# A change to a kernel

A Trainium2 kernel in raw Bass. Each change is traced through the code before it is run; then its result is given, and at the end why.

## The inputs

From the reference program:

~~~python
kernel_name = 'mk_gnn_preln_d1_gnn_r64_586c95'
~~~

The reference program's inputs, by name, type and shape:

~~~text
x: float32 [100000, 160]
src: int32 [25000]
dst: int32 [25000]
edge_attr_3: float32 [25000, 3]
edge_attr_64: float32 [25000, 64]
L0_gnn_W_skip0: float32 [64, 96]
L0_gnn_W_skip1: float32 [32, 32]
L0_gnn_W_nl0: float32 [64, 64]
L0_gnn_W_nl1: float32 [32, 32]
L0_gnn_W_fc1: float32 [64, 64]
L0_gnn_W_fc2: float32 [64, 224]
L0_gnn_W_out_s: float32 [96, 96]
L0_gnn_W_out_v: float32 [128, 32]
~~~

## The kernel

This version passes the check below. Parts that the changes do not touch are left out, as marked.

~~~python
from contextlib import ExitStack
import concourse.bass as bass
from concourse import mybir
ALU = mybir.AluOpType
ACT = mybir.ActivationFunctionType
F32 = mybir.dt.float32
F16 = mybir.dt.float16
BF16 = mybir.dt.bfloat16
I32 = mybir.dt.int32
AX_X = mybir.AxisListType.X
P = 128
EPS = 1e-5
def gnn_layer(nc, x, src, dst, edge_vec, edge_feat_t, w_skip0, w_skip1, w_nl0, w_nl1,
              w_fc1, w_fc2, w_out_s, w_out_v, out):
    N, F = x.shape
    S = w_skip0.shape[0]
    V = w_skip1.shape[0]
    SG = w_skip0.shape[1]
    W = w_fc2.shape[1]
    Z = SG + 3 * V
    assert (S, V, F, SG, W) == (64, 32, 160, 96, 224)
    ET, NT = src.shape
    GE = 4
    NG = NT // GE
    EF = w_fc1.shape[0]
    assert NT % GE == 0 and NT % 8 == 0
    G = 8
    MN = P * G
    NM = -(-N // MN)
    LAST_P = (N - (NM - 1) * MN) // G
    assert N % G == 0
    BPM = G // 2
    NB = NM * BPM
    CAP = P
    MW = 200
    LOCAL, NODE = Z, Z + 1
    TP = 2 * P + 3 * V
    CORE = GE * 64
    TS = 256
    messages = nc.dram_tensor("messages", (1 + ET * NT, MW), F32).ap()
    with ExitStack() as ctx:
        def sb(name, shape, dt=F32):
            return ctx.enter_context(nc.sbuf_tensor(name, shape, dt))
        def sem(name):
            return ctx.enter_context(nc.semaphore(name))
# ... lines 46 to 51 left out
        iota_slot = sb("iota_slot", [P, CAP], F16)
# ... lines 53 to 64 left out
        row_no = sb("row_no", [ET, 1])
        vec = sb("vec", [ET, NT, 3])
        vec_sq = sb("vec_sq", [ET, NT, 3])
        vec_d2 = sb("vec_d2", [ET, NT])
        vec_r = sb("vec_r", [ET, NT])
        half_nt = sb("half_nt", [ET, NT])
        hat = sb("hat", [ET, NT, 4])
        slots_i = sb("slots_i", [CAP, NB], I32)
        tab_row = sb("tab_row", [CAP, NB])
# ... lines 74 to 81 left out
        wo_a = sb("wo_a", [P, V + SG])
        wo_b = sb("wo_b", [P, SG + 3 * V])
        wo_c = sb("wo_c", [3 * V, 3 * V])
        BR = 8
        bin_hot = sb("bin_hot", [ET, BR, NB], BF16)
        rank_junk = sb("rank_junk", [ET, 2, NB], BF16)
        rank = sb("rank", [ET, BR])
        off_slot = sb("off_slot", [ET, GE, CAP])
        slot_t = sb("slot_t", [ET, GE, CAP], BF16)
        slot_r = sb("slot_r", [ET, GE, CAP], BF16)
        D = 4
        msg = sb("msg", [ET, 2, GE, V + MW])
        hu = sb("hu", [ET, GE, 3, V])
        zeros_w = sb("zeros_w", [ET, P])
        row0 = sb("row0", [1, MW])
        with ExitStack() as msg_ctx:
            def sb_msg(name, shape, dt=F32):
                return msg_ctx.enter_context(nc.sbuf_tensor(name, shape, dt))
            dst_g = sb_msg("dst_g", [ET, D, GE], I32)
# ... lines 101 to 118 left out
        RC = 10
        NC = NT // RC
        CREDIT = 2 * RC
        again = sb("again", [ET, 2, RC, MW])
        rel = sb("rel", [ET, 2, RC])
        macro_base = sb("macro_base", [ET, 1])
        iota_key = sb("iota_key", [ET, MN])
        key_hot = sb("key_hot", [ET, 2, MN])
        U = 4
        RP = 1
        xb = sb("xb", [P, U, G, F])
        n_stat = sb("n_stat", [P, U, G, 6])
        n_sum = sb("n_sum", [P, U, 5, G])
        n_rstd = sb("n_rstd", [P, U, G])
        n_bias = sb("n_bias", [P, U, G])
        nn = sb("nn", [P, 2, 2, F, 4])
        slot_m = sb("slot_m", [P, U, BPM], I32)
        mg = sb("mg", [P, U, BPM, MW])
        hot = sb("hot", [P, 2, BPM, 2 * P])
# ... lines 138 to 142 left out
        s_w = sem("s_w")
        s_clr = sem("s_clr")
        s_const = sem("s_const")
        s_pc = sem("s_pc")
        s_dc = sem("s_dc")
        s_tab = sem("s_tab")
        s_r = sem("s_r")
        s_wready = sem("s_wready")
        s_row0 = sem("s_row0")
        s_held = sem("s_held")
        b_hot = sem("b_hot")
        b_pre = sem("b_pre")
        b_rank = sem("b_rank")
        b_off = sem("b_off")
        b_slot = sem("b_slot")
        b_row = sem("b_row")
        b_const = sem("b_const")
        b_tab = sem("b_tab")
# ... lines 161 to 207 left out
                self.mul = sem(f"{name}_mul")
                self.res = [sem(f"{name}_res{h}") for h in range(2)]
                self.st = [sem(f"{name}_st{u}") for u in range(U)]
        main = Nodes("n")
        redo = Nodes("r")
        r_iota = sem("r_iota")
        r_key = sem("r_key")
# ... lines 215 to 218 left out
        weight_loads = [(wfc2[0:EF, :], w_fc2), (wfc2[EF:2 * EF, :], w_fc2)]
# ... lines 220 to 236 left out
        def wait(eng, s, value):
            if not (isinstance(value, int) and value <= 0):
                eng.wait_ge(s, value)
        def earlier(q, b, depth, per):
            return q // depth * per if isinstance(q, int) else (q - b) * (per // depth)
        def edge_tiles(eng, body):
            def round_b(q):
                for k in range(BR):
                    body(q * BR + k, k)
            round_b(0)
            with eng.Fori(1, NT // BR - 1) as q:
                round_b(q)
            round_b(NT // BR - 1)
        def tile_exists(t):
            return not isinstance(t, int) or 0 <= t < NT
        def groups(eng, body):
            loops = (NG - 3 - D) // D
            for q in range(D):
                body(q, q % D)
            with eng.Fori(0, loops) as r:
                for b in range(D):
                    body(D * r + (D + b), b)
            for q in range(D * (loops + 1), NG + 3):
                body(q, q % D)
        def within(q):
            return not isinstance(q, int) or 0 <= q < NG
        def chunks(eng, body):
            with eng.Fori(0, NC // 2) as r:
                body(2 * r, 0)
                body(2 * r + 1, 1)
        def macros(eng, body):
            full = (NM - 4 - U) // U
            for i in range(U):
                body(i, i % U)
            with eng.Fori(0, full) as r:
                for u in range(U):
                    body(U * r + (U + u), u)
            for i in range(U + U * full, NM):
                body(i, i % U)
        def macro_exists(i):
            return not isinstance(i, int) or 0 <= i < NM
        with ExitStack() as psum_ctx:
            def ps(name, shape, dt=F32):
                return psum_ctx.enter_context(nc.psum_tensor(name, shape, dt))
# ... lines 281 to 298 left out
            def _(sp):
# ... lines 300 to 303 left out
                for to, of in weight_loads:
                    sp.dma_start(to, of).then_inc(s_w, 16)
                sp.dma_start(messages[0:1, :], row0[:, :]).then_inc(s_row0, 16)
                def store_msgs(p, b):
                    sp.wait_ge(e_fix, p + 1)
                    rows = messages[bass.ds(p * (GE * ET) + 1, GE * ET), :]
                    sp.dma_start(rows.rearrange("(t p) c -> p t c", p=ET), msg[:, b, :, V:V + MW]).then_inc(e_st[b], 16)
                def load_f(q, c):
                    wait(sp, e_h1, q - 1)
                    sp.dma_start(ef[:, c, :], edge_feat_t[bass.ds(q * (2 * EF), 2 * EF), :]).then_inc(e_f[c], 16)
                load_f(0, 0)
                def round_e(q, b):
                    if within(q + 1):
                        load_f(q + 1, 1 - b % 2)
                    if within(q - 3):
                        store_msgs(q - 3, 1 - b % 2)
                groups(sp, round_e)
                def nodes(n, every):
                    def load_x(i, u):
                        rows = x[bass.ds(i * MN, MN), :].rearrange("(p g) f -> p g f", g=G)
                        sp.dma_start(xb[:, u, :, :], rows).then_inc(n.x[u], 16)
                    def load_last(u):
                        rows = x[(NM - 1) * MN:N, :].rearrange("(p g) f -> p g f", g=G)
                        sp.dma_start(xb[0:LAST_P, u, :, :], rows).then_inc(n.x[u], 16)
                    def store_o(i, u):
                        sp.wait_ge(n.res[0], i + 1)
                        sp.wait_ge(n.res[1], i + 1)
                        if isinstance(i, int) and i == NM - 1:
                            rows = out[(NM - 1) * MN:N, :].rearrange("(p g) f -> p g f", g=G)
                            sp.dma_start(rows, ob[0:LAST_P, u, :, :]).then_inc(n.st[u], 16)
                        else:
                            rows = out[bass.ds(i * MN, MN), :].rearrange("(p g) f -> p g f", g=G)
                            sp.dma_start(rows, ob[:, u, :, :]).then_inc(n.st[u], 16)
                    load_x(0, 0)
                    load_x(1, 1)
                    load_x(2, 2)
                    def round_n(i, u):
                        if macro_exists(i - 1):
                            store_o(i - 1, (u + 3) % U)
                        if isinstance(i, int) and i + 3 == NM - 1:
                            load_last((u + 3) % U)
                        elif macro_exists(i + 3):
                            load_x(i + 3, (u + 3) % U)
                        if every:
                            def chunk(k, b):
                                sp.wait_ge(r_used, RC * (i * NC + k - 1) + CREDIT)
                                rows = messages[bass.ds(k * (RC * ET) + 1, RC * ET), :]
                                sp.dma_start(again[:, b, :, :], rows.rearrange("(t p) c -> p t c", p=ET)
                                             ).then_inc(r_m[b], 16)
                            chunks(sp, chunk)
                    macros(sp, round_n)
                    store_o(NM - 1, (NM - 1) % U)
                    for u in range(U):
                        sp.wait_ge(n.st[u], 16 * len(range(u, NM, U)))
                nodes(main, False)
                sp.wait_ge(b_fin, 1)
                with sp.If(sp.value_load(most_i[0:1, 0:1]) > CAP):
                    nodes(redo, True)
            @block.gpsimd
            def _(pool):
                pool.memset(neg_half[:], -0.5).then_inc(s_const, 1)
                pool.memset(half_nt[:], -0.5).then_inc(s_const, 1)
                pool.memset(ident[:], 0.0).then_inc(s_pc, 1)
                pool.memset(tri_before[:], 0.0).then_inc(s_pc, 1)
                pool.memset(tri_rest[:], 0.0).then_inc(s_pc, 1)
                pool.iota(iota_i[:], pattern=[[1, 512]], base=0, channel_multiplier=0).then_inc(s_const, 1)
                pool.iota(row_i[:], pattern=[[1, 1]], base=1, channel_multiplier=1).then_inc(s_const, 1)
                pool.wait_ge(s_pc, 3)
                pool.affine_select(out=ident[:], in_=ident[:], compare_op=ALU.not_equal, fill=1.0, base=0,
                                   pattern=[[-1, P]], channel_multiplier=1).then_inc(s_const, 1)
                pool.affine_select(out=tri_before[:], in_=tri_before[:], compare_op=ALU.is_ge, fill=1.0, base=0,
                                   pattern=[[-1, ET]], channel_multiplier=1).then_inc(s_const, 1)
                pool.affine_select(out=tri_rest[:], in_=tri_rest[:], compare_op=ALU.is_gt, fill=1.0, base=0,
                                   pattern=[[1, ET]], channel_multiplier=-1).then_inc(s_const, 1)
                def tile_b(t, k):
                    wait(pool, b_tab, t - GE + 1)
                    pool.wait_ge(b_rank, t + 1)
                    pool.sem_inc(s_held, 1)
                    pool.tensor_scalar(slot_r[:, k % GE, :], iota_slot[0:ET, :], rank[:, k:k + 1], row_no[:, 0:1],
                                       ALU.is_equal, ALU.mult).then_inc(b_row, 1)
                pool.wait_ge(b_const, 1)
                edge_tiles(pool, tile_b)
                pool.wait_ge(s_tab, 1)
                pool.tensor_tensor(vec_r[:], vec_d2[:], half_nt[:], ALU.pow).then_inc(s_r, 1)
                def gathers(q, b):
                    wait(pool, e_norm, q - D + 1)
                    pool.tensor_copy(dst_g[:, b, :], dst_i[:, bass.ds(q * GE, GE)]).then_inc(e_idx, 1)
                    pool.wait_ge(e_idx, q + 1)
                    pool.sem_inc(s_held, 1)
                    for t in range(GE):
                        pool.indirect_dma_start(xg[:, b, t, :], None, x[:, :],
                                                bass.IndirectOffsetOnAxis(ap=dst_g[:, b, t:t + 1], axis=0)
                                                ).then_inc(e_x[b], 16)
                def scales(q, b):
                    pool.wait_ge(e_var, q + 1)
                    pool.tensor_tensor(e_rstd[:, b, :], e_sum[:, b, 4, :], neg_half[0:ET, 0:GE], ALU.pow).then_inc(e_pw, 1)
                    pool.wait_ge(e_pw, q + 1)
                    pool.tensor_tensor(e_bias[:, b, :], e_sum[:, b, 2, :], e_rstd[:, b, :], ALU.mult).then_inc(e_ln, 1)
                pool.wait_ge(s_in, 48)
                for q in range(3):
                    gathers(q, q)
                scales(0, 0)
                scales(1, 1)
                def round_e(q, b):
                    if within(q + 3):
                        gathers(q + 3, (b + 3) % D)
                    if within(q + 2):
                        scales(q + 2, (b + 2) % D)
                    if within(q - 1):
                        p = q - 1
                        h = hat[:, bass.ds(p * GE, GE), :]
                        pool.wait_ge(e_t1, p + 1)
                        wait(pool, e_tp, p)
                        pool.tensor_tensor(cr_a[:, :, 0:2, :], w4xv[:, :, 1:3, :],
                                           h[:, :, 2:4].unsqueeze(3).to_broadcast((ET, GE, 2, V)), ALU.mult)
                        pool.tensor_tensor(cr_a[:, :, 2, :], w4xv[:, :, 0, :],
                                           h[:, :, 1:2].to_broadcast((ET, GE, V)), ALU.mult).then_inc(e_gp, 1)
                groups(pool, round_e)
                def nodes(n, every):
                    def fetch(i, u):
                        wait(pool, n.z, 2 * (i - U) + 2)
                        pool.tensor_copy(slot_m[:, u, :], slots_i[:, bass.ds(i * BPM, BPM)]).then_inc(n.idx, 1)
                        pool.wait_ge(n.idx, i + 1)
                        pool.sem_inc(s_held, 1)
                        for k in range(BPM):
                            pool.indirect_dma_start(mg[:, u, k, :], None, messages[:, :],
                                                    bass.IndirectOffsetOnAxis(ap=slot_m[:, u, k:k + 1], axis=0)
                                                    ).then_inc(n.g[u], 16)
                    def ln_n(i, u):
                        pool.wait_ge(n.var, i + 1)
                        pool.tensor_tensor(n_rstd[:, u, :], n_sum[:, u, 4, :], neg_half[:, :], ALU.pow).then_inc(n.pw, 1)
                        pool.wait_ge(n.pw, i + 1)
                        pool.tensor_tensor(n_bias[:, u, :], n_sum[:, u, 2, :], n_rstd[:, u, :], ALU.mult).then_inc(n.ln, 1)
                    if not every:
                        fetch(0, 0)
                        fetch(1, 1)
                    ln_n(0, 0)
                    ln_n(1, 1)
                    def residual(i, u):
                        pool.wait_ge(n.mul, 2 * i + 1)
                        pool.tensor_tensor(ob[:, u, 0:RP, :], ob[:, u, 0:RP, :], xb[:, u, 0:RP, :], ALU.add).then_inc(n.res[0], 1)
                    def round_n(i, u):
                        if macro_exists(i - 1):
                            residual(i - 1, (u + 3) % U)
                        if macro_exists(i + 2):
                            if not every:
                                fetch(i + 2, (u + 2) % U)
                            ln_n(i + 2, (u + 2) % U)
                    macros(pool, round_n)
                    residual(NM - 1, (NM - 1) % U)
                pool.wait_ge(b_fin, 1)
                pool.wait_ge(s_row0, 16)
                pool.wait_ge(e_st[0], 16 * (NG // 2))
                pool.wait_ge(e_st[1], 16 * (NG // 2))
                nodes(main, False)
                pool.wait_ge(b_fin, 1)
                with pool.If(pool.value_load(most_i[0:1, 0:1]) > CAP):
                    pool.iota(iota_i[:], pattern=[[1, 4], [G, P]], base=0, channel_multiplier=0).then_inc(r_iota, 1)
                    nodes(redo, True)
            @block.vector
            def _(dve):
                steps = [0]
                def link(ins):
                    steps[0] += 1
                    ins.then_inc(s_dc, 1)
                    dve.wait_ge(s_dc, steps[0])
# ... lines 470 to 473 left out
                dve.memset(ones_bf[:], 1.0)
                dve.memset(zeros_bf[:], 0.0).then_inc(s_clr, 1)
                dve.wait_ge(s_in, 48)
                dve.wait_ge(s_const, 7)
                link(dve.tensor_tensor(vec_sq[:], vec[:], vec[:], ALU.mult))
                link(dve.tensor_tensor(vec_d2[:], vec_sq[:, :, 0], vec_sq[:, :, 1], ALU.add))
                dve.tensor_tensor(vec_d2[:], vec_d2[:], vec_sq[:, :, 2], ALU.add).then_inc(s_tab, 1)
                dve.tensor_copy(iota_bin[:], iota_i[:, 0:NB])
                dve.tensor_copy(iota_slot[:], iota_i[:, 0:CAP])
# ... lines 483 to 494 left out
                def bins_of(t, k):
                    wait(dve, b_tab, t - BR + 1)
                    dve.tensor_scalar(bin_hot[:, k, :], iota_bin[0:ET, :], bin_of[:, bass.ds(t, 1)], None,
                                      ALU.is_equal).then_inc(b_hot, 1)
                for t in range(4):
                    bins_of(t, t)
                def tile_b(t, k):
                    wait(dve, b_rank, t - 1)
                    dve.wait_ge(b_pre, t + 1)
                    dve.tensor_tensor_reduce(out=rank_junk[:, k % 2, :], in0=bin_hot[:, k, :], in1=p_cnt[k % 2], scale=1.0,
                                             scalar=0.0, op0=ALU.mult, op1=ALU.add,
                                             accum_out=rank[:, k:k + 1]).then_inc(b_rank, 1)
                    if tile_exists(t + 4):
                        bins_of(t + 4, (k + 4) % BR)
                edge_tiles(dve, tile_b)
                dve.wait_ge(b_end, 1)
                dve.reduce_max(most[:], p_cnt[(NT - 1) % 2], AX_X).then_inc(b_most, 1)
                dve.wait_ge(b_most, 1)
                dve.tensor_copy(most_i[:], most[:])
                dve.wait_ge(b_lo, 1)
                dve.scalar_tensor_tensor(out=slots_i[:], in0=p_tile, scalar=float(ET), in1=tab_row[:],
                                         op0=ALU.mult, op1=ALU.add).then_inc(b_fin, 1)
                dve.wait_ge(s_r, 1)
                link(dve.tensor_tensor(hat[:, :, 0:3], vec[:], vec_r[:, :].unsqueeze(2).to_broadcast((ET, NT, 3)), ALU.mult))
                dve.tensor_copy(hat[:, :, 3], hat[:, :, 0]).then_inc(s_tab, 1)
                dve.wait_ge(s_tab, 2)
                dve.wait_ge(s_w, 16 * len(weight_loads))
                dve.tensor_scalar(wo_a[0:S, :], wo_a[0:S, :], 1.0 / 32.0, None, ALU.mult)
                dve.tensor_scalar(wo_a[S:2 * S, :], wo_a[S:2 * S, :], 3.0 ** 0.5 / 32.0, None, ALU.mult)
                dve.tensor_scalar(wo_b[:], wo_b[:], 1.0 / 32.0, None, ALU.mult)
                dve.tensor_scalar(wo_c[:], wo_c[:], 1.5 ** 0.5 / 32.0, None, ALU.mult).then_inc(s_wready, 1)
                def layer_norm(rows, stat, sums, chain, base, done, meanwhile=(None, None)):
                    for t in range(rows.shape[1]):
                        last = dve.bn_stats(stat[:, t, :], rows[:, t, :])
                    last.then_inc(chain, 1)
                    dve.wait_ge(chain, base + 1)
                    dve.tensor_tensor(sums[:, 0, :], stat[:, :, 1], stat[:, :, 4], ALU.subtract)
                    dve.tensor_tensor(sums[:, 1, :], stat[:, :, 2], stat[:, :, 5], ALU.add)
                    dve.tensor_tensor(sums[:, 2, :], stat[:, :, 1], stat[:, :, 4], ALU.add).then_inc(chain, 1)
                    if meanwhile[0]:
                        meanwhile[0]()
                    dve.wait_ge(chain, base + 2)
                    dve.tensor_tensor(sums[:, 3, :], sums[:, 0, :], sums[:, 0, :], ALU.mult)
                    dve.tensor_scalar(sums[:, 1, :], sums[:, 1, :], 1.0 / F, EPS, ALU.mult, ALU.add)
                    dve.tensor_scalar(sums[:, 2, :], sums[:, 2, :], -0.5, None, ALU.mult).then_inc(chain, 1)
                    if meanwhile[1]:
                        meanwhile[1]()
                    dve.wait_ge(chain, base + 3)
                    dve.scalar_tensor_tensor(out=sums[:, 4, :], in0=sums[:, 3, :], scalar=0.25,
                                             in1=sums[:, 1, :], op0=ALU.mult, op1=ALU.add).then_inc(done, 1)
                def stats_e(q, b):
                    dve.wait_ge(e_x[b], earlier(q, b, D, 64) + 64)
                    wait(dve, e_norm, q - D + 1)
                    layer_norm(xg[:, b, :, :], e_stat[:, b, :, :], e_sum[:, b, :, :], e_c, 3 * q, e_var)
# ... lines 549 to 581 left out
                def complete(p, c):
                    h3 = hat[:, bass.ds(p * GE, GE), 0:3].unsqueeze(3).to_broadcast((ET, GE, 3, V))
                    v = msg[:, c, :, V + SG:V + Z].rearrange("p t (i k) -> p t i k", i=3)
                    dve.wait_ge(e_msb, 2 * p + 2)
                    wait(dve, e_fix, p)
                    dve.tensor_tensor(hu[:], msg[:, c, :, 0:V].unsqueeze(2).to_broadcast((ET, GE, 3, V)), h3,
                                      ALU.mult).then_inc(e_c4, 1)
                    dve.tensor_copy(msg[:, c, :, V + LOCAL:V + NODE + 1], place_of[:, bass.ds(p * GE, GE), :])
                    dve.wait_ge(e_c4, p + 1)
                    dve.tensor_tensor(v, v, hu[:], ALU.add).then_inc(e_fix, 1)
                stats_e(0, 0)
                stats_e(1, 1)
                def round_e(q, b):
                    if within(q + 2):
                        stats_e(q + 2, (b + 2) % D)
                    if within(q - 3):
                        complete(q - 3, (b + 1) % 2)
                    if within(q - 1):
                        products(q - 1, (b + 1) % 2)
                groups(dve, round_e)
                def nodes(n, every):
                    def stats_n(i, u, meanwhile=(None, None)):
                        dve.wait_ge(n.x[u], earlier(i, u, U, 16) + 16)
                        wait(dve, n.norm, 2 * (i - U) + 2)
                        layer_norm(xb[:, u, :, :], n_stat[:, u, :, :], n_sum[:, u, :, :], n.c, 3 * i, n.var,
                                   meanwhile)
                    def hot_n(i, u, bins=range(BPM)):
                        if 0 in bins:
                            dve.wait_ge(n.g[u], earlier(i, u, U, 64) + 64)
                            wait(dve, n.z, 2 * (i - 2) + 2)
                        for k in bins:
                            last = dve.tensor_scalar(hot[:, u % 2, k, :], iota_local[:], mg[:, u, k, LOCAL:LOCAL + 1],
                                                     None, ALU.is_equal)
                        if BPM - 1 in bins:
                            last.then_inc(n.hot, 1)
                    def gate(i, u, h):
                        if h == 0:
                            wait(dve, n.st[u], earlier(i, u, U, 16))
                        dve.wait_ge(n.sg, 2 * i + h + 1)
                        z = q_z[h]
                        o = ob[:, u, 4 * h:4 * h + 4, :]
                        dve.tensor_tensor(o[:, :, 0:S], z[:, :, 0:S], sg[:, h, :, 0:S], ALU.mult)
                        dve.tensor_tensor(o[:, :, S:F].rearrange("p t (i k) -> p t i k", i=3),
                                          z[:, :, SG:Z].rearrange("p t (i k) -> p t i k", i=3),
                                          sg[:, h, :, S:SG].unsqueeze(2).to_broadcast((P, 4, 3, V)),
                                          ALU.mult).then_inc(n.mul, 1)
                    def residual(i, u):
                        dve.wait_ge(n.mul, 2 * i + 2)
                        dve.tensor_tensor(ob[:, u, RP:G, :], ob[:, u, RP:G, :], xb[:, u, RP:G, :], ALU.add).then_inc(n.res[1], 1)
                    def places(i):
                        def chunk(k, b):
# ... lines 633 to 638 left out
                            for t in range(RC):
                                m = c * RC + t
                                dve.wait_ge(r_used, m - 1 + CREDIT)
                                dve.tensor_scalar(key_hot[:, t % 2, :], iota_key[:], rel[:, b, t:t + 1], None,
                                                  ALU.is_equal).then_inc(n.hot, 1)
                        chunks(dve, chunk)
                        dve.tensor_scalar(macro_base[:], macro_base[:], float(MN), None, ALU.add).then_inc(r_base, 1)
                        dve.wait_ge(r_base, i + 1)
                    stats_n(0, 0)
                    stats_n(1, 1)
                    if not every:
                        hot_n(0, 0)
                    def round_n(i, u):
                        if macro_exists(i - 1):
                            gate(i - 1, (u + 3) % U, 1)
                            residual(i - 1, (u + 3) % U)
                        if macro_exists(i + 1) and not every:
                            hots = [lambda b=b: hot_n(i + 1, (u + 1) % U, b) for b in (range(0, 2), range(2, 4))]
                        else:
                            hots = [None, None]
                        if macro_exists(i + 2):
                            stats_n(i + 2, (u + 2) % U, hots)
                        else:
                            for h in hots:
                                if h:
                                    h()
                        if every:
                            places(i)
                        gate(i, u, 0)
                    macros(dve, round_n)
                    gate(NM - 1, (NM - 1) % U, 1)
                    residual(NM - 1, (NM - 1) % U)
                nodes(main, False)
                dve.wait_ge(b_fin, 1)
                with dve.If(dve.value_load(most_i[0:1, 0:1]) > CAP):
                    dve.wait_ge(r_iota, 1)
# ... lines 675 to 678 left out
                    nodes(redo, True)
            @block.scalar
            def _(act):
                act.wait_ge(b_const, 1)
                def slots_of(t, k):
                    act.activation(slot_t[:, k % GE, :], off_slot[:, k % GE, :], ACT.Relu,
                                   bias=tile_no[:, bass.ds(t, 1)], scale=neg_tile[:, bass.ds(t, 1)]).then_inc(b_slot, 1)
                def tile_b(t, k):
                    wait(act, b_tab, t - GE + 1)
                    wait(act, b_off, t)
                    act.wait_ge(b_rank, t + 1)
                    act.activation(off_slot[:, k % GE, :], iota_slot[0:ET, :], ACT.Abs, bias=rank[:, k:k + 1],
                                   scale=-1.0).then_inc(b_off, 1)
                    if tile_exists(t - 1):
                        slots_of(t - 1, (k - 1) % BR)
                edge_tiles(act, tile_b)
                act.wait_ge(b_off, NT)
                slots_of(NT - 1, (NT - 1) % BR)
                act.wait_ge(b_end, 1)
                act.activation(tab_row[:], p_row, ACT.Copy).then_inc(b_lo, 1)
                def norm_e(q, b, tiles):
                    act.wait_ge(e_ln, q + 1)
                    wait(act, e_t, q - 1)
                    for t in tiles:
                        last = act.activation(hn[:, b % 2, :, t], xg[:, b, t, :], ACT.Relu,
                                              bias=e_bias[:, b, t:t + 1], scale=e_rstd[:, b, t:t + 1])
                    if GE - 1 in tiles:
                        last.then_inc(e_norm, 1)
                norm_e(0, 0, range(GE))
                def round_e(q, b):
                    c = b % 2
                    def take(t):
                        p = q - 2
                        if within(p):
                            act.wait_ge(e_tt, GE * p + t + 1)
                            wait(act, e_m, GE * p + t - 1)
                            act.activation(tpt[:, t % 2, :], p_tt, ACT.Copy).then_inc(e_ttsb, 1)
                    def put(p, c, j):
                        if within(p):
                            act.wait_ge(e_m, GE * p + 2 * j + 2)
                            if j == 0:
                                wait(act, e_st[c], earlier(p, c, 2, 16))
                            act.activation(msg[:, c, 2 * j:2 * j + 2, 0:V + Z], p_m, ACT.Copy).then_inc(e_msb, 1)
                    if within(q):
                        act.wait_ge(e_t, q + 1)
                        wait(act, e_xs, q - 1)
                        act.activation(ht[:, c, :], p_t, ACT.Copy)
                        act.activation(hz[:, c, :], p_tz, ACT.Copy).then_inc(e_ht, 1)
                    put(q - 3, 1 - c, 1)
                    take(0)
                    if within(q):
                        act.wait_ge(e_h1, q + 1)
                        wait(act, e_w, q)
                        act.activation(hid[:], p_h, ACT.Relu).then_inc(e_hid, 1)
                    take(1)
                    if within(q + 1):
                        norm_e(q + 1, (b + 1) % D, range(0, 2))
                    take(2)
                    put(q - 2, c, 0)
                    if within(q + 1):
                        norm_e(q + 1, (b + 1) % D, range(2, 4))
                    take(3)
                    if within(q):
                        act.wait_ge(e_w, q + 1)
                        wait(act, e_tp, q - 1)
                        act.activation(w_sb[:, c, :, :], p_w, ACT.Copy).then_inc(e_wsb, 1)
                groups(act, round_e)
                def nodes(n, every):
                    def norm(i, u, h):
                        act.wait_ge(n.ln, i + 1)
                        wait(act, n.t, 2 * (i - 2) + h + 1)
                        for g in range(4 * h, 4 * h + 4):
                            last = act.activation(nn[:, u % 2, h, :, g % 4], xb[:, u, g, :], ACT.Relu,
                                                  bias=n_bias[:, u, g:g + 1], scale=n_rstd[:, u, g:g + 1])
                        last.then_inc(n.norm, 1)
                    def evacuate(i, h):
                        act.wait_ge(n.t, 2 * i + h + 1)
                        wait(act, n.z, 2 * i + h - 1)
                        act.activation(nt_a[:, h, :], q_t[h], ACT.Copy)
                        act.activation(nt_z[:, h, :], q_tz[h], ACT.Copy).then_inc(n.ht, 1)
                    def sigmoids(i, h):
                        act.wait_ge(n.z, 2 * i + h + 1)
                        wait(act, n.mul, 2 * i + h - 1)
                        act.activation(sg[:, h, :, :], q_z[h][:, :, 0:SG], ACT.Sigmoid).then_inc(n.sg, 1)
                    norm(0, 0, 0)
                    norm(0, 0, 1)
                    evacuate(0, 0)
                    def round_n(i, u):
                        if macro_exists(i - 1):
                            sigmoids(i - 1, 1)
                        evacuate(i, 1)
                        if macro_exists(i + 1):
                            norm(i + 1, (u + 1) % U, 0)
                        sigmoids(i, 0)
                        if macro_exists(i + 1):
                            evacuate(i + 1, 0)
                            norm(i + 1, (u + 1) % U, 1)
                    macros(act, round_n)
                    sigmoids(NM - 1, 1)
                nodes(main, False)
                act.wait_ge(b_fin, 1)
                with act.If(act.value_load(most_i[0:1, 0:1]) > CAP):
                    nodes(redo, True)
# ... lines 782 to 787 left out
                def count(k, tri, of):
                    return pe.matmul(p_cnt[k % 2], tri[:], bin_hot[:, of % BR, :], start=False, stop=False,
                                     skip_group_check=True)
                def table(t, k):
                    pe.wait_ge(b_slot, t + 1)
                    pe.wait_ge(b_row, t + 1)
                    for o, slot in ((p_tile, slot_t), (p_row, slot_r)):
                        last = pe.matmul(o, slot[:, k % GE, :], bin_hot[:, k, :], start=False, stop=False,
                                         skip_group_check=True)
                    last.then_inc(b_tab, 1)
# ... lines 798 to 801 left out
                def tile_b(t, k):
                    if tile_exists(t + 2):
                        pe.wait_ge(b_hot, t + 3)
                    pe.wait_ge(b_rank, t + 1)
                    count(k, tri_rest, k)
                    if tile_exists(t + 2):
                        count(k, ones_bf, k + 1)
                        count(k, tri_before, k + 2).then_inc(b_pre, 1)
                    if tile_exists(t - 2):
                        table(t - 2, (k - 2) % BR)
# ... lines 812 to 894 left out
                def nodes(n, every):
                    def turn(i, u, h):
                        pe.wait_ge(n.norm, 2 * i + h + 1)
                        wait(pe, n.ht, 2 * i + h - 1)
                        for t in range(4):
                            pe.transpose(q_t[h][:, t * P:(t + 1) * P], nn[:, u % 2, h, 0:P, t], ident[:])
                        pe.transpose(q_tz[h], nn[:, u % 2, h, P:F, :], ident[:]).then_inc(n.t, 1)
                    def skip(i, h):
                        z = q_z[h]
                        pe.wait_ge(n.ht, 2 * i + h + 1)
                        wait(pe, n.mul, 2 * i + h - 1)
                        for t in range(4):
                            pe.matmul(z[:, t, 0:F], nt_a[:, h, t * P:(t + 1) * P], wsk_a[:], start=(t % 2 == 0),
                                      stop=False, skip_group_check=True)
                        for j in range(2):
                            last = pe.matmul(z[:, 2 * j:2 * j + 2, F:Z], nt_z[:, h, :],
                                             wsk_z[:, 2 * V * j:2 * V * j + 2 * V],
                                             start=False, stop=every, skip_group_check=True)
                        return last
                    def add(i, u, h):
                        if h == 0:
                            pe.wait_ge(n.hot, i + 1)
                        for t in range(4):
                            g = 4 * h + t
                            last = pe.matmul(q_z[h][:, t, 0:Z], hot[:, u % 2, g // 2, (g % 2) * P:(g % 2) * P + P],
                                             mg[:, u, g // 2, 0:Z], start=False, stop=True, skip_group_check=True)
                        last.then_inc(n.z, 1)
                    def add_every(i):
                        def chunk(k, b):
                            for t in range(RC):
                                pe.wait_ge(n.hot, (i * NC + k) * RC + t + 1)
                                for g in range(G):
                                    last = pe.matmul(q_z[g // 4][:, g % 4, 0:Z], key_hot[:, t % 2, g * P:g * P + P],
                                                     again[:, b, t, 0:Z], start=False, stop=True, skip_group_check=True)
                                last.then_inc(r_used, 1)
                        chunks(pe, chunk)
                        for h in range(2):
                            pe.matmul(q_z[h][:, 0, 0:Z], zeros_w[:], again[:, 0, 0, 0:Z], start=False, stop=True,
                                      skip_group_check=True).then_inc(n.z, 1)
                    turn(0, 0, 0)
                    def round_n(i, u):
                        turn(i, u, 1)
                        skip(i, 0)
                        if not every:
                            add(i, u, 0)
                        if macro_exists(i + 1):
                            turn(i + 1, (u + 1) % U, 0)
                        skip(i, 1)
                        if every:
                            add_every(i)
                        else:
                            add(i, u, 1)
                    macros(pe, round_n)
# ... lines 948 to 952 left out
_WEIGHTS = ["W_skip0", "W_skip1", "W_nl0", "W_nl1", "W_fc1", "W_fc2", "W_out_s", "W_out_v"]
def _swap(a, rows, cols):
    import numpy as _np
    n = a.shape[0]
    v = a[:, 64:].reshape(n, rows, cols).transpose(0, 2, 1).reshape(n, rows * cols)
    return _np.ascontiguousarray(_np.concatenate([a[:, :64], v], axis=1))
# ... lines 959 to 973 left out
def kernel(**inputs):
# ... lines 975 to 979 left out
    args = [nc.dram_tensor(n, a.shape, _mybir.dt.from_np(a.dtype), kind="ExternalInput").ap()
            for n, a in arrays.items()]
    out = nc.dram_tensor("out_0_dram", arrays["x"].shape, _mybir.dt.float32, kind="ExternalOutput").ap()
# ... lines 983 to 986 left out
~~~

## The check

Each version is built for the chip and then run in the instruction-level simulator with its race detector on. The run must end, and the outputs must be finite and agree with the reference within bounds. A version can fail by a data race, a semaphore race, a deadlock, NaN or inf, wrong values, a read of memory that it has not written, or a refusal by the build. The simulator fills memory that was never written with NaN and refuses most reads of bytes that still belong to an earlier tile. The race detector takes semaphore waits and drains, with what follows from them, as order. Queue order serves between TensorE's matmuls and transposes, except in the row-tile case below; on another engine it does not order a compute instruction's write after an earlier compute instruction's read, whatever the distance. It also counts as data races, when nothing orders them, two engines on one PSUM bank and 32-partition quadrant, reads included; two matmuls from different row tiles of one tiling mode into one bank and quadrant; and two Pool instructions in which different Q7 cores both read or both write the same 16 partitions, the cores being counted from each operand's start partition. A wait on an engine's compute instruction covers its earlier compute instructions. Most reads of SBUF or PSUM bytes last written under another tensor's name are refused, padding included.

## Change 1, to the kernel above

~~~diff
--- before.py
+++ after.py
@@ -67,7 +67,7 @@
         vec_sq = sb("vec_sq", [ET, NT, 3])
         vec_d2 = sb("vec_d2", [ET, NT])
         vec_r = sb("vec_r", [ET, NT])
-        half_nt = sb("half_nt", [ET, NT])
+        vec_n = sb("vec_n", [ET, 2, NT])
         hat = sb("hat", [ET, NT, 4])
         slots_i = sb("slots_i", [CAP, NB], I32)
         tab_row = sb("tab_row", [CAP, NB])
@@ -94,6 +94,14 @@
         hu = sb("hu", [ET, GE, 3, V])
         zeros_w = sb("zeros_w", [ET, P])
         row0 = sb("row0", [1, MW])
+        U = 4
+        RP = 1
+        xb = sb("xb", [P, U, G, F])
+        n_stat = sb("n_stat", [P, U, G, 6])
+        n_sum = sb("n_sum", [P, U, 5, G])
+        n_rstd = sb("n_rstd", [P, U, G])
+        n_bias = sb("n_bias", [P, U, G])
+        nn = sb("nn", [P, 2, 2, F, 4])
         with ExitStack() as msg_ctx:
             def sb_msg(name, shape, dt=F32):
                 return msg_ctx.enter_context(nc.sbuf_tensor(name, shape, dt))
@@ -124,14 +132,6 @@
         macro_base = sb("macro_base", [ET, 1])
         iota_key = sb("iota_key", [ET, MN])
         key_hot = sb("key_hot", [ET, 2, MN])
-        U = 4
-        RP = 1
-        xb = sb("xb", [P, U, G, F])
-        n_stat = sb("n_stat", [P, U, G, 6])
-        n_sum = sb("n_sum", [P, U, 5, G])
-        n_rstd = sb("n_rstd", [P, U, G])
-        n_bias = sb("n_bias", [P, U, G])
-        nn = sb("nn", [P, 2, 2, F, 4])
         slot_m = sb("slot_m", [P, U, BPM], I32)
         mg = sb("mg", [P, U, BPM, MW])
         hot = sb("hot", [P, 2, BPM, 2 * P])
@@ -208,6 +208,7 @@
                 self.mul = sem(f"{name}_mul")
                 self.res = [sem(f"{name}_res{h}") for h in range(2)]
                 self.st = [sem(f"{name}_st{u}") for u in range(U)]
+        OPEN, ROUNDS = "open", "rounds"
         main = Nodes("n")
         redo = Nodes("r")
         r_iota = sem("r_iota")
@@ -317,8 +318,7 @@
                         load_f(q + 1, 1 - b % 2)
                     if within(q - 3):
                         store_msgs(q - 3, 1 - b % 2)
-                groups(sp, round_e)
-                def nodes(n, every):
+                def nodes(n, every, parts=(OPEN, ROUNDS)):
                     def load_x(i, u):
                         rows = x[bass.ds(i * MN, MN), :].rearrange("(p g) f -> p g f", g=G)
                         sp.dma_start(xb[:, u, :, :], rows).then_inc(n.x[u], 16)
@@ -334,9 +334,12 @@
                         else:
                             rows = out[bass.ds(i * MN, MN), :].rearrange("(p g) f -> p g f", g=G)
                             sp.dma_start(rows, ob[:, u, :, :]).then_inc(n.st[u], 16)
-                    load_x(0, 0)
-                    load_x(1, 1)
-                    load_x(2, 2)
+                    if OPEN in parts:
+                        load_x(0, 0)
+                        load_x(1, 1)
+                        load_x(2, 2)
+                    if ROUNDS not in parts:
+                        return
                     def round_n(i, u):
                         if macro_exists(i - 1):
                             store_o(i - 1, (u + 3) % U)
@@ -355,14 +358,15 @@
                     store_o(NM - 1, (NM - 1) % U)
                     for u in range(U):
                         sp.wait_ge(n.st[u], 16 * len(range(u, NM, U)))
-                nodes(main, False)
+                nodes(main, False, (OPEN,))
+                groups(sp, round_e)
+                nodes(main, False, (ROUNDS,))
                 sp.wait_ge(b_fin, 1)
                 with sp.If(sp.value_load(most_i[0:1, 0:1]) > CAP):
                     nodes(redo, True)
             @block.gpsimd
             def _(pool):
                 pool.memset(neg_half[:], -0.5).then_inc(s_const, 1)
-                pool.memset(half_nt[:], -0.5).then_inc(s_const, 1)
                 pool.memset(ident[:], 0.0).then_inc(s_pc, 1)
                 pool.memset(tri_before[:], 0.0).then_inc(s_pc, 1)
                 pool.memset(tri_rest[:], 0.0).then_inc(s_pc, 1)
@@ -375,16 +379,6 @@
                                    pattern=[[-1, ET]], channel_multiplier=1).then_inc(s_const, 1)
                 pool.affine_select(out=tri_rest[:], in_=tri_rest[:], compare_op=ALU.is_gt, fill=1.0, base=0,
                                    pattern=[[1, ET]], channel_multiplier=-1).then_inc(s_const, 1)
-                def tile_b(t, k):
-                    wait(pool, b_tab, t - GE + 1)
-                    pool.wait_ge(b_rank, t + 1)
-                    pool.sem_inc(s_held, 1)
-                    pool.tensor_scalar(slot_r[:, k % GE, :], iota_slot[0:ET, :], rank[:, k:k + 1], row_no[:, 0:1],
-                                       ALU.is_equal, ALU.mult).then_inc(b_row, 1)
-                pool.wait_ge(b_const, 1)
-                edge_tiles(pool, tile_b)
-                pool.wait_ge(s_tab, 1)
-                pool.tensor_tensor(vec_r[:], vec_d2[:], half_nt[:], ALU.pow).then_inc(s_r, 1)
                 def gathers(q, b):
                     wait(pool, e_norm, q - D + 1)
                     pool.tensor_copy(dst_g[:, b, :], dst_i[:, bass.ds(q * GE, GE)]).then_inc(e_idx, 1)
@@ -402,8 +396,14 @@
                 pool.wait_ge(s_in, 48)
                 for q in range(3):
                     gathers(q, q)
-                scales(0, 0)
-                scales(1, 1)
+                def tile_b(t, k):
+                    wait(pool, b_tab, t - GE + 1)
+                    pool.wait_ge(b_rank, t + 1)
+                    pool.sem_inc(s_held, 1)
+                    pool.tensor_scalar(slot_r[:, k % GE, :], iota_slot[0:ET, :], rank[:, k:k + 1], row_no[:, 0:1],
+                                       ALU.is_equal, ALU.mult).then_inc(b_row, 1)
+                pool.wait_ge(b_const, 1)
+                edge_tiles(pool, tile_b)
                 def round_e(q, b):
                     if within(q + 3):
                         gathers(q + 3, (b + 3) % D)
@@ -418,8 +418,7 @@
                                            h[:, :, 2:4].unsqueeze(3).to_broadcast((ET, GE, 2, V)), ALU.mult)
                         pool.tensor_tensor(cr_a[:, :, 2, :], w4xv[:, :, 0, :],
                                            h[:, :, 1:2].to_broadcast((ET, GE, V)), ALU.mult).then_inc(e_gp, 1)
-                groups(pool, round_e)
-                def nodes(n, every):
+                def nodes(n, every, parts=(OPEN, ROUNDS)):
                     def fetch(i, u):
                         wait(pool, n.z, 2 * (i - U) + 2)
                         pool.tensor_copy(slot_m[:, u, :], slots_i[:, bass.ds(i * BPM, BPM)]).then_inc(n.idx, 1)
@@ -434,11 +433,14 @@
                         pool.tensor_tensor(n_rstd[:, u, :], n_sum[:, u, 4, :], neg_half[:, :], ALU.pow).then_inc(n.pw, 1)
                         pool.wait_ge(n.pw, i + 1)
                         pool.tensor_tensor(n_bias[:, u, :], n_sum[:, u, 2, :], n_rstd[:, u, :], ALU.mult).then_inc(n.ln, 1)
+                    if OPEN in parts:
+                        ln_n(0, 0)
+                        ln_n(1, 1)
+                    if ROUNDS not in parts:
+                        return
                     if not every:
                         fetch(0, 0)
                         fetch(1, 1)
-                    ln_n(0, 0)
-                    ln_n(1, 1)
                     def residual(i, u):
                         pool.wait_ge(n.mul, 2 * i + 1)
                         pool.tensor_tensor(ob[:, u, 0:RP, :], ob[:, u, 0:RP, :], xb[:, u, 0:RP, :], ALU.add).then_inc(n.res[0], 1)
@@ -451,11 +453,15 @@
                             ln_n(i + 2, (u + 2) % U)
                     macros(pool, round_n)
                     residual(NM - 1, (NM - 1) % U)
+                scales(0, 0)
+                scales(1, 1)
+                nodes(main, False, (OPEN,))
+                groups(pool, round_e)
                 pool.wait_ge(b_fin, 1)
                 pool.wait_ge(s_row0, 16)
                 pool.wait_ge(e_st[0], 16 * (NG // 2))
                 pool.wait_ge(e_st[1], 16 * (NG // 2))
-                nodes(main, False)
+                nodes(main, False, (ROUNDS,))
                 pool.wait_ge(b_fin, 1)
                 with pool.If(pool.value_load(most_i[0:1, 0:1]) > CAP):
                     pool.iota(iota_i[:], pattern=[[1, 4], [G, P]], base=0, channel_multiplier=0).then_inc(r_iota, 1)
@@ -474,7 +480,7 @@
                 dve.memset(ones_bf[:], 1.0)
                 dve.memset(zeros_bf[:], 0.0).then_inc(s_clr, 1)
                 dve.wait_ge(s_in, 48)
-                dve.wait_ge(s_const, 7)
+                dve.wait_ge(s_const, 6)
                 link(dve.tensor_tensor(vec_sq[:], vec[:], vec[:], ALU.mult))
                 link(dve.tensor_tensor(vec_d2[:], vec_sq[:, :, 0], vec_sq[:, :, 1], ALU.add))
                 dve.tensor_tensor(vec_d2[:], vec_d2[:], vec_sq[:, :, 2], ALU.add).then_inc(s_tab, 1)
@@ -514,15 +520,6 @@
                 dve.wait_ge(b_lo, 1)
                 dve.scalar_tensor_tensor(out=slots_i[:], in0=p_tile, scalar=float(ET), in1=tab_row[:],
                                          op0=ALU.mult, op1=ALU.add).then_inc(b_fin, 1)
-                dve.wait_ge(s_r, 1)
-                link(dve.tensor_tensor(hat[:, :, 0:3], vec[:], vec_r[:, :].unsqueeze(2).to_broadcast((ET, NT, 3)), ALU.mult))
-                dve.tensor_copy(hat[:, :, 3], hat[:, :, 0]).then_inc(s_tab, 1)
-                dve.wait_ge(s_tab, 2)
-                dve.wait_ge(s_w, 16 * len(weight_loads))
-                dve.tensor_scalar(wo_a[0:S, :], wo_a[0:S, :], 1.0 / 32.0, None, ALU.mult)
-                dve.tensor_scalar(wo_a[S:2 * S, :], wo_a[S:2 * S, :], 3.0 ** 0.5 / 32.0, None, ALU.mult)
-                dve.tensor_scalar(wo_b[:], wo_b[:], 1.0 / 32.0, None, ALU.mult)
-                dve.tensor_scalar(wo_c[:], wo_c[:], 1.5 ** 0.5 / 32.0, None, ALU.mult).then_inc(s_wready, 1)
                 def layer_norm(rows, stat, sums, chain, base, done, meanwhile=(None, None)):
                     for t in range(rows.shape[1]):
                         last = dve.bn_stats(stat[:, t, :], rows[:, t, :])
@@ -589,8 +586,6 @@
                     dve.tensor_copy(msg[:, c, :, V + LOCAL:V + NODE + 1], place_of[:, bass.ds(p * GE, GE), :])
                     dve.wait_ge(e_c4, p + 1)
                     dve.tensor_tensor(v, v, hu[:], ALU.add).then_inc(e_fix, 1)
-                stats_e(0, 0)
-                stats_e(1, 1)
                 def round_e(q, b):
                     if within(q + 2):
                         stats_e(q + 2, (b + 2) % D)
@@ -598,8 +593,7 @@
                         complete(q - 3, (b + 1) % 2)
                     if within(q - 1):
                         products(q - 1, (b + 1) % 2)
-                groups(dve, round_e)
-                def nodes(n, every):
+                def nodes(n, every, parts=(OPEN, ROUNDS)):
                     def stats_n(i, u, meanwhile=(None, None)):
                         dve.wait_ge(n.x[u], earlier(i, u, U, 16) + 16)
                         wait(dve, n.norm, 2 * (i - U) + 2)
@@ -644,8 +638,11 @@
                         chunks(dve, chunk)
                         dve.tensor_scalar(macro_base[:], macro_base[:], float(MN), None, ALU.add).then_inc(r_base, 1)
                         dve.wait_ge(r_base, i + 1)
-                    stats_n(0, 0)
-                    stats_n(1, 1)
+                    if OPEN in parts:
+                        stats_n(0, 0)
+                        stats_n(1, 1)
+                    if ROUNDS not in parts:
+                        return
                     if not every:
                         hot_n(0, 0)
                     def round_n(i, u):
@@ -668,7 +665,25 @@
                     macros(dve, round_n)
                     gate(NM - 1, (NM - 1) % U, 1)
                     residual(NM - 1, (NM - 1) % U)
-                nodes(main, False)
+                stats_e(0, 0)
+                stats_e(1, 1)
+                dve.wait_ge(s_r, 1)
+                link(dve.reciprocal(vec_r[:], vec_r[:]))
+                link(dve.tensor_tensor(vec_n[:, 0, :], vec_r[:], vec_r[:], ALU.mult))
+                link(dve.tensor_tensor(vec_n[:, 1, :], vec_n[:, 0, :], vec_d2[:], ALU.mult))
+                link(dve.tensor_scalar(vec_n[:, 0, :], vec_n[:, 1, :], -0.5, 1.5, ALU.mult, ALU.add))
+                link(dve.tensor_tensor(vec_r[:], vec_r[:], vec_n[:, 0, :], ALU.mult))
+                link(dve.tensor_tensor(hat[:, :, 0:3], vec[:], vec_r[:, :].unsqueeze(2).to_broadcast((ET, NT, 3)), ALU.mult))
+                dve.tensor_copy(hat[:, :, 3], hat[:, :, 0]).then_inc(s_tab, 1)
+                dve.wait_ge(s_tab, 2)
+                dve.wait_ge(s_w, 16 * len(weight_loads))
+                dve.tensor_scalar(wo_a[0:S, :], wo_a[0:S, :], 1.0 / 32.0, None, ALU.mult)
+                dve.tensor_scalar(wo_a[S:2 * S, :], wo_a[S:2 * S, :], 3.0 ** 0.5 / 32.0, None, ALU.mult)
+                dve.tensor_scalar(wo_b[:], wo_b[:], 1.0 / 32.0, None, ALU.mult)
+                dve.tensor_scalar(wo_c[:], wo_c[:], 1.5 ** 0.5 / 32.0, None, ALU.mult).then_inc(s_wready, 1)
+                nodes(main, False, (OPEN,))
+                groups(dve, round_e)
+                nodes(main, False, (ROUNDS,))
                 dve.wait_ge(b_fin, 1)
                 with dve.If(dve.value_load(most_i[0:1, 0:1]) > CAP):
                     dve.wait_ge(r_iota, 1)
@@ -679,6 +694,8 @@
                     nodes(redo, True)
             @block.scalar
             def _(act):
+                act.wait_ge(s_tab, 1)
+                act.activation(vec_r[:], vec_d2[:], ACT.Sqrt).then_inc(s_r, 1)
                 act.wait_ge(b_const, 1)
                 def slots_of(t, k):
                     act.activation(slot_t[:, k % GE, :], off_slot[:, k % GE, :], ACT.Relu,
@@ -704,7 +721,6 @@
                                               bias=e_bias[:, b, t:t + 1], scale=e_rstd[:, b, t:t + 1])
                     if GE - 1 in tiles:
                         last.then_inc(e_norm, 1)
-                norm_e(0, 0, range(GE))
                 def round_e(q, b):
                     c = b % 2
                     def take(t):
@@ -742,8 +758,7 @@
                         act.wait_ge(e_w, q + 1)
                         wait(act, e_tp, q - 1)
                         act.activation(w_sb[:, c, :, :], p_w, ACT.Copy).then_inc(e_wsb, 1)
-                groups(act, round_e)
-                def nodes(n, every):
+                def nodes(n, every, parts=(OPEN, ROUNDS)):
                     def norm(i, u, h):
                         act.wait_ge(n.ln, i + 1)
                         wait(act, n.t, 2 * (i - 2) + h + 1)
@@ -760,8 +775,11 @@
                         act.wait_ge(n.z, 2 * i + h + 1)
                         wait(act, n.mul, 2 * i + h - 1)
                         act.activation(sg[:, h, :, :], q_z[h][:, :, 0:SG], ACT.Sigmoid).then_inc(n.sg, 1)
-                    norm(0, 0, 0)
-                    norm(0, 0, 1)
+                    if OPEN in parts:
+                        norm(0, 0, 0)
+                        norm(0, 0, 1)
+                    if ROUNDS not in parts:
+                        return
                     evacuate(0, 0)
                     def round_n(i, u):
                         if macro_exists(i - 1):
@@ -775,7 +793,10 @@
                             norm(i + 1, (u + 1) % U, 1)
                     macros(act, round_n)
                     sigmoids(NM - 1, 1)
-                nodes(main, False)
+                norm_e(0, 0, range(GE))
+                nodes(main, False, (OPEN,))
+                groups(act, round_e)
+                nodes(main, False, (ROUNDS,))
                 act.wait_ge(b_fin, 1)
                 with act.If(act.value_load(most_i[0:1, 0:1]) > CAP):
                     nodes(redo, True)
~~~

### Trace

1. The hunks in order.
 - SBUF: `half_nt` goes, `vec_n` [ET,2,NT] comes. `xb`, `n_stat`, `n_sum`, `n_rstd`, `n_bias`, `nn` move ahead of `msg_ctx`.
 - `OPEN, ROUNDS` are added.
 - SP: three `load_x` run before `groups`.
 - Pool: the `half_nt` memset and the pow go; `gathers` 0-2 precede `edge_tiles`; `scales` 0-1 and `ln_n` 0-1 precede `groups`.
 - DVE: `s_const` wait 7 becomes 6; `stats_e` 0-1, the reciprocal and Newton chain, weight scaling and `stats_n` 0-1 run before `groups`.
 - ACT: Sqrt into `vec_r` first; `norm(0,0,0)` and `norm(0,0,1)` before `groups`.
 - No printed PE line changes.

2. Space. Per partition the moved tensors take xb 4·8·160·4 = 20480, n_stat 768, n_sum 640, n_rstd 128, n_bias 128, nn 2·2·160·4·4 = 10240; in all 32384 bytes. In the node phase this is the same total in another place; in the message phase it is added. Lines 101 to 118, which size that phase, are left out, so the peak cannot be formed.

3. Does the count of `s_const` hold? Increments now: neg_half, iota_i, row_i, ident, tri_before, tri_rest = 6. DVE waits for 6, so every constant is complete there. Any wait on it in left-out lines is unknown.

4. The new root. DVE finishes `vec_d2` with `s_tab` = 1. ACT waits `s_tab` 1, writes `vec_r`, increments `s_r`; DVE waits `s_r` 1, then inverts in place. With r = 1/sqrt(d2): vec_n[0] = r², vec_n[1] = r²·d2, vec_n[0] = 1.5 − 0.5·vec_n[1], vec_r = r·vec_n[0]. That is the Newton step for d2^−0.5, so a loose Sqrt table is refined. Each step goes through `link`, which increments `s_dc` and waits for its own count, so the overwrite of vec_n[0] follows its earlier read. The Trainium skill's VectorE page warns that a same-engine read after write needs a semaphore; `link` gives one. A zero d2 would give inf under the old pow as well as here.
 All operands are fp32 SBUF, starting at partition 0. `hat` column 3 is copied after its `link`, and `s_tab` 2 is waited before `groups`. Pool reads `hat` only after `e_t1`, which the product rounds on DVE raise; the exact line is left out.

5. Does Pool's new order deadlock? `gathers` 0, 1, 2 wait `e_norm` for q − 3 ≤ 0, that is, nothing, and `s_in` 48. `edge_tiles` needs `b_rank` from DVE, which does not need Pool's gathers. After `b_fin`, DVE runs `stats_e(0,0)` on `e_x[0]` ≥ 64, already issued, raising `e_var` to 1. Pool `scales(0,0)` then runs, likewise 1. `ln_n(0,0)` needs `n.var` 1, from `stats_n(0,0)`, which needs `n.x[0]` 16; SP issued that before its groups. DVE before it needs `s_r` (ACT's first instruction) and `s_w` (SP's early loads). ACT `norm_e(0)` needs `e_ln` 1, `norm(0,0,·)` needs `n.ln` 1. There is no edge back to a group round, so the opening drains on every engine.

6. Semaphore bases after the split. `stats_n(2)` in round 0 has chain base 6, following 0 and 3 in OPEN. `ln_n(2)` waits `n.var` 3. `norm(1,1,0)` waits `n.t` −1, none. The last trips are unchanged, and redo takes both parts in its old order.

7. Early writes into the moved buffers: xb slots 0-2, `nn[:,0]` and the statistics. Allocated outside `msg_ctx`, they do not share bytes with xg, hn or the rest. Slot 3 is first loaded in round 0 of ROUNDS. The short last load leaves older bytes of the same tensor `xb`, as before.

8. The removed order: formerly `n.ln` followed Pool's waits on all `e_st`, so `n.norm` and hence PE's first `turn` followed the whole message phase. Now `n.norm` = 2 is reached before `groups`. What can PE, ACT and DVE touch too early?
 - SBUF: Pool's `fetch` still follows `e_st` and `b_fin`; `hot_n(0,0)` waits `n.g[0]` 64, which follows fetch.
 - ACT `evacuate(0,0)` writes `nt_a` after its own last `put`, which waited `e_m` for the last matmul of group NG−1. By then tpt and its producers were consumed through that chain. DVE's remaining `complete(NG-1)` uses `msg`, `hu`, `hat`, `place_of`; `msg`, `hu` and `hat` are printed outside `msg_ctx`.

9. PSUM under the same early `n.norm`. PE's `turn(0,0,0)` and `turn(0,0,1)` wait `n.norm` 1 and 2, with no positive `n.ht` wait. They write q_t[0], q_tz[0], q_t[1], q_tz[1]. `skip(0,0)` waits `n.ht` 1, which ACT raises after its last `put`, so q_z is ordered after every ACT message read. Outstanding when PE leaves its groups is the last `put(NG-1, ·, 1)`, ACT reading `p_m`; earlier ACT copies appear covered by the `take` handshakes. So the question is whether `p_m` shares a bank with q_t or q_tz. The PSUM skill page makes a PE write beside an ACT read in one bank and quadrant an error. The layout (lines 281 to 298) and PE's lines 812 to 894 and 948 to 952 are left out, so neither a shared bank nor an extra wait can be read. This stays open and is not evidence of a failure by itself.

10. Remaining neighbours: the Pool instructions moved together all start at partition 0, so cores keep their own partitions; `dst_g` is followed by the `e_idx` wait before the gathers read it. `neg_half` is covered for `scales` by DVE's `s_const` wait before `e_var`.

11. Weighing: every printed chain closes, with no certain fault. The riskiest new access is PE's first two `turn`s beside ACT's last read of `p_m`, closed only by a layout that keeps them in separate banks or by an unseen wait; next is the added 32384 bytes in the message phase. For the SBUF side, the line that closes the risk is `act.wait_ge(e_m, GE * p + 2 * j + 2)` ahead of `evacuate(0, 0)`. The forecast is a pass, with a PSUM data race as the leading alternative.

Verdict before the run: it passes the check (chance of passing: 64 in 100).

### Result

The version passed the check.

## Why change 1 passed

A near version read memory that it had not written, or went out of bounds:

~~~text
RuntimeError: Attempt to read data for sbuf tensor xb (id: 79) accessed memory that's potentially conflicting with
  - tp (line 99, 
~~~

From that version to this one:

~~~diff
--- before.py
+++ after.py
@@ -95,4 +95,12 @@
         zeros_w = sb("zeros_w", [ET, P])
         row0 = sb("row0", [1, MW])
+        U = 4
+        RP = 1
+        xb = sb("xb", [P, U, G, F])
+        n_stat = sb("n_stat", [P, U, G, 6])
+        n_sum = sb("n_sum", [P, U, 5, G])
+        n_rstd = sb("n_rstd", [P, U, G])
+        n_bias = sb("n_bias", [P, U, G])
+        nn = sb("nn", [P, 2, 2, F, 4])
         with ExitStack() as msg_ctx:
             def sb_msg(name, shape, dt=F32):
@@ -125,12 +133,4 @@
         iota_key = sb("iota_key", [ET, MN])
         key_hot = sb("key_hot", [ET, 2, MN])
-        U = 4
-        RP = 1
-        xb = sb("xb", [P, U, G, F])
-        n_stat = sb("n_stat", [P, U, G, 6])
-        n_sum = sb("n_sum", [P, U, 5, G])
-        n_rstd = sb("n_rstd", [P, U, G])
-        n_bias = sb("n_bias", [P, U, G])
-        nn = sb("nn", [P, 2, 2, F, 4])
         slot_m = sb("slot_m", [P, U, BPM], I32)
         mg = sb("mg", [P, U, BPM, MW])
~~~

The change starts the node phase's opening before the message loop. SP now runs `nodes(main, False, (OPEN,))` ahead of `groups(sp, round_e)`, so `load_x(0, 0)` to `load_x(2, 2)` fill `xb`. `stats_n`, `ln_n` and `norm` then write `n_stat`, `n_sum`, `n_rstd`, `n_bias` and `nn` while the message buffers are still in use.

What keeps this right is the place of `xb = sb("xb", [P, U, G, F])` and its five companions: ahead of `with ExitStack() as msg_ctx:`. They are taken while nothing of `msg_ctx` has been released, so they share no bytes with it.

In the near version the same lines stood after `key_hot`, in the set allocated once the message buffers' context had closed, and so reused their addresses. Its message says so: a read of `xb` met bytes "potentially conflicting with" `tp`, a message tensor. The read is likely a `bn_stats` on `xb` or the `Relu` of `norm`; the message does not name the instruction. The two versions differ in nothing but those allocation lines.

The rule, from the message and the stated check, is that most reads of bytes last written under another tensor's name are refused. On a chip the overlap would let one phase overwrite the other's data (not run).

The trace in hindsight. The forecast was right. Step 7 decided it: the moved tensors, "Allocated outside `msg_ctx`", share no bytes with the message buffers, and the near run confirms that this is the point. The reason given is too loose, since the near version's lines also stood outside `msg_ctx`, after it had closed; what counts is that they now stand ahead of it. The closing step nevertheless ranked the `turn` writes beside `p_m` as riskiest, weighed the allocation only for its added bytes, and named the `e_m` wait, not the place of `xb`, as the line that closes the SBUF side. Recounted: 20480 + 768 + 640 + 128 + 128 + 10240 = 32384 bytes, and six `s_const` increments, both as written. Step 4 is wrong about a zero d2: the reciprocal is inf, `vec_n[:, 0, :]` times `vec_d2` is then inf times 0, and `vec_r` ends as NaN, not the inf that the step states. No printed line proves another step false. The pass settles the open space total of step 2 and, for the simulator, the unseen `s_const` waits of step 3 and the `p_m` bank question of step 9. Steps 2, 3, 4, 8 and 9 leaned on left-out lines.

To carry over. When a later phase's loads or first computations are moved ahead of an earlier phase, check that every buffer they touch is allocated before the scope opens whose released bytes the later phase used to reuse.
